# A change to a kernel

A Trainium2 kernel in Tile for eight cores. Each change is traced through the code before it is run; then its result is given, and at the end why.

## The inputs

From the reference program:

~~~python
kernel_name = 'mk_prb_d1_jaxref_r4_607e33'
_drawn_inputs = setup_float32
def setup_float32(seed: int=0):
    np.random.seed(seed)
    _w = jnp.asarray
    def _L0_attn_setup():
        import jax, jax.numpy as jnp
        import numpy as np
        EMBED_DIM = 256
        NUM_HEADS = 16
        HEAD_DIM = EMBED_DIM // NUM_HEADS
        SCALING = HEAD_DIM ** (-0.5)
        key = jax.random.key(0)
        k1, k2, k3, k4, k5 = jax.random.split(key, 5)
        B, S, E, H = (2, 512, EMBED_DIM, NUM_HEADS)
        x = jax.random.normal(k1, (B, S, E), dtype=jnp.float32)
        W_A = jax.random.normal(k2, (H, E), dtype=jnp.float32) * E ** (-0.5)
        W_V = jax.random.normal(k3, (E, E), dtype=jnp.float32) * E ** (-0.5)
        W_O = jax.random.normal(k4, (E, E), dtype=jnp.float32) * E ** (-0.5)
        b_O = jax.random.normal(k5, (E,), dtype=jnp.float32) * 0.01
        return {'x': x, 'W_A': W_A, 'W_V': W_V, 'W_O': W_O, 'b_O': b_O}
    _L0_attn_in = _L0_attn_setup()
    def _L0_ffn_setup():
        import jax, jax.numpy as jnp
        import numpy as np
        B, S, D, E, K = (4, 512, 256, 8, 2)
        H = 4 * D
        key = jax.random.key(0)
        k0, k1, k2, k3 = jax.random.split(key, 4)
        x = jax.random.normal(k0, (B, S, D), dtype=jnp.float32)
        router_w = jax.random.normal(k1, (E, D), dtype=jnp.float32) * 0.02
        w1 = jax.random.normal(k2, (E, H, D), dtype=jnp.float32) * 0.02
        w2 = jax.random.normal(k3, (E, D, H), dtype=jnp.float32) * 0.02
        return {'x': x, 'router_w': router_w, 'w1': w1, 'w2': w2}
    _L0_ffn_in = _L0_ffn_setup()
    _d = {'L0_attn_x': _L0_attn_in['x'], 'L0_attn_W_A': _L0_attn_in['W_A'], 'L0_attn_W_V': _L0_attn_in['W_V'], 'L0_attn_W_O': _L0_attn_in['W_O'], 'L0_attn_b_O': _L0_attn_in['b_O'], 'L0_ffn_router_w': _L0_ffn_in['router_w'], 'L0_ffn_w1': _L0_ffn_in['w1'], 'L0_ffn_w2': _L0_ffn_in['w2']}
    _x0 = _d['L0_attn_x']
    _d['L0_attn_x'] = jax.random.normal(jax.random.fold_in(jax.random.key(0), 1), (4, 1024, 256), dtype=_x0.dtype)
    del _x0
    return _d
def setup_float32(seed=0):
    import zlib
    import numpy as np
    out = dict(_drawn_inputs(seed))
    spreads = {}
    factors = {'L0_attn_W_A': 2.862, 'L0_attn_b_O': 5.825}
    for name, (base, spread) in spreads.items():
        noise = np.random.default_rng([zlib.crc32(name.encode()), seed]).standard_normal(out[name].shape)
        drawn = base * np.exp(spread * noise) if base else spread * noise
        out[name] = jnp.asarray(drawn.astype(out[name].dtype))
    for name, factor in factors.items():
        out[name] = (out[name] * factor).astype(out[name].dtype)
    return out
def setup_inputs():
    return {k: jnp.asarray(v).astype(jnp.bfloat16) for k, v in setup_float32(0).items()}
~~~

## The kernel

This version passes the check below.

~~~python
import concourse.bass as bass
import concourse.tile as tile
from concourse import mybir
from concourse.libnrt import PhysicalAddress, get_dma_mask_from_physical, logical_to_physical_core_id
BF = mybir.dt.bfloat16
F32 = mybir.dt.float32
U32 = mybir.dt.uint32
I32 = mybir.dt.int32
ALU = mybir.AluOpType
ACT = mybir.ActivationFunctionType
AX = mybir.AxisListType
ET = mybir.EngineType
GROUPS = [list(range(8))]
def input_shard_spec():
    return {"L0_attn_x": (("core_a", "core_b"), None, None)}
def kernel(tc, ins, outs):
    nc = tc.nc
    x = ins["L0_attn_x"]
    WA, WV, WO, bO = ins["L0_attn_W_A"], ins["L0_attn_W_V"], ins["L0_attn_W_O"], ins["L0_attn_b_O"]
    RW, W1, W2 = ins["L0_ffn_router_w"], ins["L0_ffn_w1"], ins["L0_ffn_w2"]
    out = outs[0]
    NG = 3
    NJ = (4, 2, 4)
    CAPS = (64, 96)
    PE, DVE, AC, PL, SP = ET.PE, ET.DVE, ET.Activation, ET.Pool, ET.SP
    with (
        tc.tile_pool(name="const", bufs=1) as cp,
        tc.tile_pool(name="work", bufs=1) as wp,
        tc.tile_pool(name="small", bufs=1) as sp,
        tc.tile_pool(name="dram", bufs=1, space=bass.MemoryType.DRAM) as dp,
        tc.tile_pool(name="pmv", bufs=3, space=bass.MemoryType.PSUM) as pmv,
        tc.tile_pool(name="pma", bufs=3, space=bass.MemoryType.PSUM) as pma,
        tc.tile_pool(name="pac", bufs=2, space=bass.MemoryType.PSUM) as pac,
        tc.manual_schedule(engines={PE, DVE, AC, PL}),
    ):
        def pv():
            return pmv.tile([128, 512], F32, name="mv_ps")
        def pa_():
            return pma.tile([128, 512], F32, name="ma_ps")
        def bf(t):
            return t[:].bitcast(BF)
        xb = wp.tile([128, 8, 256], BF, name="xb")
        xv = x[0].rearrange("(b p) f -> p b f", p=128)
        ra = wp.tile([24, 256], BF, name="ra")
        nc.sync.dma_start(out=xb[:, 0:4, :], in_=xv[:, 0:4, :])
        nc.scalar.dma_start(out=xb[:, 4:8, :], in_=xv[:, 4:8, :])
        nc.gpsimd.dma_start(out=ra[0:8, :], in_=RW[:, :])
        nc.gpsimd.dma_start(out=ra[8:24, :], in_=WA[:, :])
        par_t = nc.tensor.partition_id() % 2
        pid = nc.sync.partition_id()
        par_s = pid % 2
        wv_s = wp.tile([128, 256], BF, name="wv_s")
        nc.sync.dma_start(out=wv_s[:], in_=WV[bass.ds(par_s * 128, 128), :])
        w1_s = wp.tile([128, 8, 256], BF, name="w1_s")
        nc.sync.dma_start(out=w1_s[:], in_=W1[bass.ds(pid, 1)].rearrange("o (t p) d -> p (o t) d", p=128))
        w2_s = wp.tile([128, 2, 1024], BF, name="w2_s")
        nc.sync.dma_start(out=w2_s[:], in_=W2[bass.ds(pid, 1)].rearrange("o (t p) h -> p (o t) h", p=128))
        wo_s = wp.tile([128, 2, 256], BF, name="wo_s")
        nc.sync.dma_start(out=wo_s[:], in_=WO[:, :].rearrange("(t p) e -> p t e", p=128))
        bo_s = wp.tile([128, 256], BF, name="bo_s")
        nc.sync.dma_start(out=bo_s[:], in_=bO[:].rearrange("(o f) -> o f", o=1).to_broadcast([128, 256]))
        ones = cp.tile([128, 128], BF, name="ones")
        nc.vector.memset(ones[:], 1.0)
        epst = cp.tile([128, 1], F32, name="epst")
        nc.vector.memset(epst[:], 1e-5)
        par_v = nc.vector.partition_id() % 2
        par_a = nc.scalar.partition_id() % 2
        dummy = sp.tile([128, 1], F32, name="dummy")
        def act_table(fn):
            nc.scalar.activation(dummy[:], epst[:], fn)
        act_table(ACT.Gelu)
        def diag(dt, name, op, base, step, mult):
            t = cp.tile([128, 128], dt, name=name)
            nc.gpsimd.memset(t[:], 1.0)
            nc.gpsimd.affine_select(out=t[:], in_=t[:], compare_op=op, fill=0.0, base=base, pattern=[[step, 128]], channel_multiplier=mult)
            return t
        mhalf = cp.tile([128, 1], F32, name="mhalf")
        nc.vector.memset(mhalf[:], -0.5)
        ident = diag(BF, "ident", ALU.is_equal, 0, -1, 1)
        e8 = cp.tile([128, 8], F32, name="e8")
        nc.gpsimd.iota(e8[:], pattern=[[1, 8]], base=0, channel_multiplier=0, allow_small_or_imprecise_dtypes=True)
        upper = diag(BF, "upper", ALU.is_gt, 0, 1, -1)
        iot = cp.tile([128, 96, 8], BF, name="iot")
        nc.gpsimd.iota(iot[:], pattern=[[1, 96], [0, 8]], base=1, channel_multiplier=0, allow_small_or_imprecise_dtypes=True)
        caps = cp.tile([128, 4, 8], BF, name="caps")
        for k in range(2):
            nc.gpsimd.memset(caps[:, k::2, :], CAPS[k])
        warm = pac.tile([128, 512], F32, name="acc")
        def warm_up(n):
            for _ in range(n):
                nc.tensor.matmul(warm[:, 0:128], lhsT=ones[:], rhs=ones[:], start=True, stop=True)
        warm_up(20)
        SC, VC = nc.scalar.copy, nc.vector.tensor_copy
        row_t = (par_t * 4, 4 - par_t * 4)
        row_v = (par_v * 4, 4 - par_v * 4)
        st = sp.tile([128, 8, 6], F32, name="st")
        mv = sp.tile([128, 8, 2], F32, name="mv")
        rs = sp.tile([128, 8], F32, name="rs")
        def stats(b):
            hf, q = divmod(b, 4)
            nc.vector.bn_stats(st[:, b, :], xb[:, bass.ds(row_v[hf] + q, 1), :])
        def aggr(b):
            nc.vector.bn_aggr(mv[:, b, :], st[:, b, :])
        def rstd(lo, hi):
            nc.gpsimd.tensor_tensor(rs[:, lo:hi], mv[:, lo:hi, 1], epst[:].to_broadcast([128, hi - lo]), op=ALU.add)
            nc.gpsimd.tensor_tensor(rs[:, lo:hi], rs[:, lo:hi], mhalf[:].to_broadcast([128, hi - lo]), op=ALU.pow)
        xT = wp.tile([128, 2, 2, 512], BF, name="xT")
        raT = wp.tile([128, 2, 24], BF, name="raT")
        def x_transposes(tp, hf, dh, c0, qs=range(4)):
            for k, q in enumerate(qs):
                nc.tensor.transpose(tp[:, c0 + k * 128 : c0 + k * 128 + 128], xb[:, bass.ds(row_t[hf] + q, 1), dh * 128 : dh * 128 + 128].rearrange("p o d -> p (o d)"), ident[:])
        tp0, tp1, tp2, rps = bf(pa_()), bf(pv()), bf(pa_()), pa_()
        x_transposes(tp0, 0, 0, 0)
        x_transposes(tp1, 0, 1, 0, (0, 1))
        x_transposes(tp2, 0, 1, 0, (2, 3))
        for dh in range(2):
            nc.tensor.matmul(rps[:, dh * 24 : dh * 24 + 24], lhsT=ra[:, dh * 128 : dh * 128 + 128], rhs=ident[0:24, 0:24], start=True, stop=True)
        SC(xT[:, 0, 0, :], tp0[:, 0:512])
        SC(xT[:, 0, 1, 256:512], tp2[:, 0:256])
        SC(raT[:], rps[:, 0:48].rearrange("p (t n) -> p t n", t=2))
        for b in range(3):
            stats(b)
        VC(xT[:, 0, 1, 0:256], tp1[:, 0:256])
        stats(3)
        for b in range(4):
            aggr(b)
        vsum = sp.tile([128, 1], F32, name="vsum")
        wvc = wp.tile([128, 256], BF, name="wvc")
        nc.scalar.activation(wvc[:], wv_s[:], ACT.Identity, accum_out=vsum[:])
        nc.scalar.mul(vsum[:], vsum[:], -1.0 / 256.0)
        nc.scalar.activation(wvc[:], wv_s[:], ACT.Identity, bias=vsum[:, 0:1])
        warm_up(4)
        lgs = []
        def logits(hf):
            lg = pv()
            for q in range(4):
                for dh in range(2):
                    nc.tensor.matmul(lg[:, q * 24 : q * 24 + 24], lhsT=xT[:, hf, dh, q * 128 : q * 128 + 128], rhs=raT[:, dh, :], start=(dh == 0), stop=(dh == 1))
            if hf == 0:
                for dh in range(2):
                    nc.tensor.matmul(lg[:, 96:120], lhsT=ones[:], rhs=raT[:, dh, :], start=(dh == 0), stop=(dh == 1))
            return lg
        def logits_copy(hf, lg):
            n = 120 if hf == 0 else 96
            lgt = sp.tile([128, 120], F32, name=f"lg{hf}")
            nc.vector.tensor_copy(lgt[:, 0:n], lg[:, 0:n])
            lgs.append(lgt)
        lg0 = logits(0)
        def s48(nm, dt=F32):
            return sp.tile([128, 4, 8], dt, name=nm)
        def bc(ap, shape=(128, 4, 8)):
            return ap.unsqueeze(len(shape) - 1).to_broadcast(list(shape))
        l = s48("l")
        nmr = sp.tile([128, 4], F32, name="nmr")
        mx = s48("mx")
        ix = s48("ix", U32)
        oh = sp.tile([128, 4, 2, 8], F32, name="oh")
        mask = s48("mask", BF)
        rstd(0, 4)
        def route(hf, lg):
            qs = range(2 * hf, 2 * hf + 2)
            sl = slice(2 * hf, 2 * hf + 2)
            lraw = lg[:, 0:96].rearrange("p (q n) -> p q n", q=4)
            nc.vector.tensor_tensor(l[:, sl], lg[:, 96:104].unsqueeze(1).to_broadcast([128, 2, 8]), bc(mv[:, sl, 0], (128, 2, 8)), op=ALU.mult)
            nc.vector.tensor_tensor(l[:, sl], lraw[:, sl, 0:8], l[:, sl], op=ALU.subtract)
            for q in qs:
                nc.vector.max(mx[:, q, :], l[:, q, :])
        def choose(hf):
            qs = range(2 * hf, 2 * hf + 2)
            sl = slice(2 * hf, 2 * hf + 2)
            for q in qs:
                nc.vector.max_index(ix[:, q, :], mx[:, q, :], l[:, q, :])
            nc.vector.tensor_tensor(oh[:, sl], e8[:].unsqueeze(1).unsqueeze(1).to_broadcast([128, 2, 2, 8]), ix[:, sl, 0:2].unsqueeze(3).to_broadcast([128, 2, 2, 8]), op=ALU.is_equal)
            nc.vector.tensor_tensor(mask[:, sl], oh[:, sl, 0, :], oh[:, sl, 1, :], op=ALU.add)
        route(0, lg0)
        choose(0)
        nc.vector.scalar_tensor_tensor(nmr[:], mv[:, 0:4, 0], -1.0, rs[:, 0:4], op0=ALU.mult, op1=ALU.mult)
        logits_copy(0, lg0)
        sw = lgs[0][:, 96:120]
        xn = wp.tile([128, 4, 256], BF, name="xn")
        def xq(par, q):
            return xb[:, bass.ds(par * 4 + q, 1), :]
        w1T = wp.tile([128, 2, 1024], BF, name="w1T")
        def w1_trans(dh):
            tp = bf(pa_())
            for t in range(8):
                nc.tensor.transpose(tp[:, t * 128 : t * 128 + 128], w1_s[:, t, dh * 128 : dh * 128 + 128], ident[:])
            return tp
        w1p = w1_trans(0)
        SC(w1T[:, 0, :], w1p[:])
        tpx = bf(pa_())
        for dh in range(2):
            x_transposes(tpx, 1, dh, dh * 512)
        wvT = wp.tile([128, 2, 128], BF, name="wvT")
        tp = bf(pv())
        for u in range(2):
            nc.tensor.transpose(tp[:, u * 128 : u * 128 + 128], wvc[:, u * 128 : u * 128 + 128], ident[:])
        SC(wvT[:].rearrange("p t n -> p (t n)"), tp[:, 0:256])
        w1p = w1_trans(1)
        vps = {}
        def make_v(hf):
            vps[hf] = pac.tile([128, 512], F32, name="acc")
            for q in range(4):
                for dh in range(2):
                    nc.tensor.matmul(vps[hf][:, q * 128 : q * 128 + 128], lhsT=xT[:, hf, dh, q * 128 : q * 128 + 128], rhs=wvT[:, dh, :], start=(dh == 0), stop=(dh == 1))
        for q in range(2):
            nc.scalar.activation(xn[:, q : q + 1, :], xq(par_a, q), ACT.Identity, bias=nmr[:, q : q + 1], scale=rs[:, q : q + 1])
        nc.scalar.copy(xT[:, 1, :, :].rearrange("p t n -> p (t n)"), tpx[:])
        ppp = pv()
        posm = s48("posm", BF)
        def count(hf):
            c, q = hf * 16, hf * 2
            nc.tensor.matmul(ppp[:, c : c + 16], lhsT=upper[:], rhs=mask[:, q : q + 2, :], start=True, stop=False, skip_group_check=True)
            nc.tensor.matmul(ppp[:, c + 8 : c + 16], lhsT=ones[:], rhs=mask[:, q, :], start=False, stop=True, skip_group_check=True)
            if hf == 1:
                for k in range(2):
                    nc.tensor.matmul(ppp[:, 32:40], lhsT=ones[:], rhs=mask[:, k, :], start=(k == 0), stop=(k == 1), skip_group_check=True)
        def place(hf):
            sl = slice(hf * 2, hf * 2 + 2)
            nc.vector.scalar_tensor_tensor(posm[:, sl], ppp[:, hf * 16 : hf * 16 + 16].rearrange("p (q e) -> p q e", e=8), 1.0, mask[:, sl], op0=ALU.add, op1=ALU.mult)
        count(0)
        make_v(0)
        place(0)
        P = wp.tile([128, 4, 96, 8], BF, name="P")
        def blocks(g):
            return (1, 3) if g == 1 else (g, g + 1)
        def slots(g):
            return slice(0, 64) if g % 2 == 0 else slice(64, 96)
        def build_P(g):
            sl = slots(g)
            for q in blocks(g):
                nc.vector.tensor_tensor(P[:, q, sl, :], iot[:, sl, :], posm[:, q : q + 1, :].to_broadcast([128, sl.stop - sl.start, 8]), op=ALU.is_equal)
        xs = [wp.tile([128, 8, 2, 16 * NJ[g]], BF, name=f"xs{g}") for g in range(NG)]
        xr = [wp.tile([128, 8, 2, 16 * NJ[g]], BF, name=f"xr{g}") for g in range(NG)]
        ys = [wp.tile([128, NJ[g], 256], BF, name=f"y{g}") for g in range(NG)]
        yr = [wp.tile([128, NJ[g], 256], BF, name=f"yr{g}") for g in range(NG)]
        attR = wp.tile([128, 512], BF, name="attR")
        every = [wp.tile([128, 8, 256], BF, name=f"every{q}") for q in range(4)]
        with tc.collective(replica_groups=GROUPS, shared_outs=[t[:] for t in (*xr, *yr, attR, *every)], sems=17) as cc:
            def p2p(sends, engines=()):
                for arm in tc.SwitchCoreId([PL, *engines]):
                    r = arm.logical % 8
                    chip = [logical_to_physical_core_id(arm.logical - r + k, arm.node_id_4) for k in range(8)]
                    masks = [get_dma_mask_from_physical(p, arm.pa.phys) for p in chip]
                    for sem, dst, src, target, after in sends:
                        if target is None:
                            after(r, masks)
                            continue
                        if target(r) == r:
                            after(r, masks)
                            continue
                        phys = chip[target(r)]
                        pa = PhysicalAddress.from_phys(phys, node_id=arm.node_id_4)
                        mask = get_dma_mask_from_physical(arm.pa.phys, phys)
                        cc.remote_dma(dst(r), src, remote_sem=sem(mask), pid=pa.pnc, routing_id=pa.rid, dma_engine_mask=mask)
                        after(r, masks)
            def dispatch(g, engs, after=None):
                n = 128 * NJ[g]
                pss = [pa_() if engs[dh] is SC else pv() for dh in range(2)]
                sl = slots(g)
                for q in blocks(g):
                    for dh in range(2):
                        nc.tensor.matmul(pss[dh][:, 0:n], lhsT=xn[:, q, dh * 128 : dh * 128 + 128], rhs=P[:, q, sl, :], start=(q == blocks(g)[0]), stop=(q == blocks(g)[-1]))
                for dh in range(2):
                    engs[dh](xs[g][:, :, dh, :], pss[dh][:, 0:n].rearrange("p (s e) -> p e s", e=8))
                if after:
                    after()
                inc = cc.remote_dma_broadcast_einops(
                    xr[g][:].rearrange("p r t s -> p r (t s)"), xs[g][:].rearrange("p r t s -> p r (t s)"), remote_sem=cc.sems[g], rearrange="R P S F -> S P R F")
                cc.wait_inc(cc.sems[g], inc, acquire=[xr[g][:]])
            build_P(0)
            route(1, lgs[0])
            dispatch(0, (VC, SC), lambda: SC(w1T[:, 1, :], w1p[:]))
            choose(1)
            w2T = wp.tile([128, 8, 256], BF, name="w2T")
            def w2_trans(k, eng):
                tp = bf(pa_() if eng is SC else pv())
                for hb in range(4):
                    for dh in range(2):
                        h0 = (k * 4 + hb) * 128
                        nc.tensor.transpose(tp[:, hb * 256 + dh * 128 : hb * 256 + dh * 128 + 128], w2_s[:, dh, h0 : h0 + 128], ident[:])
                eng(w2T[:, k * 4 : k * 4 + 4, :].rearrange("p t n -> p (t n)"), tp[:])
            woT = wp.tile([128, 2, 256], BF, name="woT")
            def wo_trans():
                tp = bf(pv())
                for u in range(2):
                    fo = (par_t * 128, 128 - par_t * 128)[u]
                    for t in range(2):
                        nc.tensor.transpose(tp[:, u * 256 + t * 128 : u * 256 + t * 128 + 128], wo_s[:, t, bass.ds(fo, 128)], ident[:])
                nc.vector.tensor_copy(woT[:].rearrange("p t n -> p (t n)"), tp[:, 0:512])
            flip = diag(BF, "flip", ALU.is_equal, -127, 1, 1)
            identF = diag(F32, "identF", ALU.is_equal, 0, -1, 1)
            zb = dp.tile([72, 128], BF, name="zb")
            onesF = cp.tile([72, 128], F32, name="onesF")
            nc.gpsimd.memset(onesF[:], 1.0)
            same = cp.tile([72, 72], F32, name="same")
            nc.gpsimd.memset(same[:], 1.0)
            for base, sgn in ((0, 1), (7, -1)):
                nc.gpsimd.affine_select(out=same[:], in_=same[:], compare_op=ALU.is_ge, fill=0.0, base=base, pattern=[[-9 * sgn, 8], [0, 9]], channel_multiplier=sgn)
            pi = cp.tile([128, 1], I32, name="pi")
            nc.gpsimd.iota(pi[:], pattern=[[0, 1]], base=0, channel_multiplier=1)
            slot = cp.tile([128, 6], F32, name="slot")
            nc.gpsimd.iota(slot[:], pattern=[[16, 6]], base=1, channel_multiplier=0, allow_small_or_imprecise_dtypes=True)
            pf = cp.tile([128, 1], F32, name="pf")
            make_v(1)
            count(1)
            place(1)
            build_P(2)
            for q in (2, 3):
                nc.vector.tensor_scalar(xn[:, q : q + 1, :], xq(par_v, q), mv[:, q, 0:1], rs[:, q : q + 1], op0=ALU.subtract, op1=ALU.mult)
            lg1 = logits(1)
            logits_copy(1, lg1)
            w2_trans(0, SC)
            w2_trans(1, SC)
            spill = sp.tile([128, 8], F32, name="spill")
            shift = sp.tile([128, 8], F32, name="shift")
            nc.vector.tensor_scalar(spill[:], ppp[:, 32:40], float(CAPS[0]), 0.0, op0=ALU.subtract, op1=ALU.max)
            nc.vector.scalar_tensor_tensor(shift[:], posm[:, 3, :], float(CAPS[0]), spill[:], op0=ALU.is_gt, op1=ALU.mult)
            nc.vector.tensor_tensor(posm[:, 3, :], posm[:, 3, :], shift[:], op=ALU.add)
            wo_trans()
            stats(4)
            stats(5)
            stats(6)
            stats(7)
            for b in range(4, 8):
                aggr(b)
            rstd(4, 8)
            hT = [wp.tile([128, 8, 128 * NJ[g]], BF, name=f"hT{g}") for g in range(NG)]
            def ffn1(g, hb):
                ps = pa_()
                n = 128 * NJ[g]
                for dh in range(2):
                    nc.tensor.matmul(ps[:, 0:n], lhsT=w1T[:, dh, hb * 128 : hb * 128 + 128], rhs=xr[g][:, :, dh, :], start=(dh == 0), stop=(dh == 1))
                nc.scalar.activation(hT[g][:, hb, :].rearrange("p (j r a) -> p r j a", j=NJ[g], r=8), ps[:, 0:n].rearrange("p (r j a) -> p r j a", r=8, j=NJ[g]), ACT.Gelu)
            ffn1(0, 0)
            ffn1(0, 1)
            dispatch(2, (VC, VC))
            build_P(1)
            ovf = s48("ovf", BF)
            nc.vector.tensor_tensor(ovf[:], posm[:], caps[:], op=ALU.is_gt)
            ffn1(0, 2)
            ffn1(0, 3)
            zlo = sp.tile([128, 2, 4, 8], F32, name="zlo")
            zf = sp.tile([128, 8, 9], F32, name="zf")
            for hf in range(2):
                nc.vector.tensor_tensor(zlo[:, hf], sw[:, bass.ds(par_v * 8 + 8, 8)].unsqueeze(1).to_broadcast([128, 4, 8]), bc(mv[:, hf * 4 : hf * 4 + 4, 0]), op=ALU.mult)
            for hf in range(2):
                zraw = lgs[hf][:, 0:96].rearrange("p (q n) -> p q n", q=4)[:, :, bass.ds(par_v * 8 + 8, 8)]
                nc.vector.tensor_tensor(zlo[:, hf], zraw, zlo[:, hf], op=ALU.subtract)
            for hf in range(2):
                rsr = rs[:, hf * 4 : hf * 4 + 4][:, ::-1]
                nc.vector.tensor_tensor(zf[:].rearrange("p h b -> p b h")[:, bass.ds(row_v[1 - hf], 4), :], zlo[:, hf, ::-1, :], bc(rsr), op=ALU.mult)
            nc.vector.tensor_copy(zf[:, :, 8], zf[:, :, 7])
            ffn1(0, 4)
            ffn1(0, 5)
            dispatch(1, (VC, VC))
            ffn1(0, 6)
            zt = pv()
            nc.tensor.matmul(zt[0:72, 0:128], lhsT=zf[:].rearrange("p h b -> p (h b)"), rhs=identF[:], start=True, stop=True)
            zts = sp.tile([72, 128], F32, name="zts")
            nc.vector.tensor_copy(zts[:], zt[0:72, 0:128])
            zm = sp.tile([72, 1], F32, name="zm")
            nc.vector.tensor_reduce(zm[:], zts[:], axis=AX.X, op=ALU.max)
            ffn1(0, 7)
            def send_y(g, sem, sl):
                inc = cc.remote_dma_broadcast_einops(yr[g][:, sl], ys[g][:, sl], remote_sem=cc.sems[sem], rearrange="R (S a) j f -> S (R a) j f")
                cc.wait_inc(cc.sems[sem], inc, acquire=[yr[g][:, sl]])
            def ffn2(g, j):
                ps = pv()
                for hb in range(8):
                    nc.tensor.matmul(ps[:, 0:256], lhsT=hT[g][:, hb, j * 128 : j * 128 + 128], rhs=w2T[:, hb, :], start=(hb == 0), stop=(hb == 7))
                nc.vector.tensor_copy(ys[g][:, j, :], ps[:, 0:256])
                if j == NJ[g] - 1 and g < 2:
                    send_y(g, 4 + g, slice(0, NJ[g]))
            act_table(ACT.Exp)
            ovs = sp.tile([1, 9], F32, name="ovs")
            ovn = sp.tile([1, 9], I32, name="ovn")
            def flag_overflow():
                ps = pa_()
                nc.tensor.matmul(ps[0:1, 0:32], lhsT=ones[:, 0:1], rhs=ovf[:], start=True, stop=True)
                nc.vector.tensor_reduce(ovs[:, 0:8], ps[0:1, 0:32].rearrange("p (q e) -> p e q", q=4), axis=AX.X, op=ALU.max)
                nc.vector.tensor_reduce(ovs[:, 8:9], ps[0:1, 0:32], axis=AX.X, op=ALU.max)
                nc.vector.tensor_copy(ovn[:], ovs[:])
            real = sp.tile([72, 1], F32, name="real")
            nc.vector.tensor_reduce(real[:], same[:], axis=AX.X, op=ALU.max)
            gate = s48("gate")
            nc.vector.tensor_tensor(gate[:], l[:], bc(mx[:, :, 0]), op=ALU.subtract)
            nc.vector.tensor_tensor(gate[:], gate[:], bc(rs[:, 0:4]), op=ALU.mult)
            ffn2(0, 0)
            zt2 = pa_()
            nc.tensor.matmul(zt2[0:1, 0:72], lhsT=zm[:], rhs=identF[0:72, 0:72], start=True, stop=True)
            zm8 = sp.tile([1, 8], F32, name="zm8")
            nc.vector.tensor_reduce(zm8[:], zt2[0:1, 0:72].rearrange("p (h b) -> p h b", b=9), axis=AX.X, op=ALU.max)
            zm72 = sp.tile([1, 8, 9], F32, name="zm72")
            nc.vector.tensor_scalar(zm72[:], zm8[:].unsqueeze(2).to_broadcast([1, 8, 9]), -0.25, None, op0=ALU.mult)
            flag_overflow()
            ffn2(0, 1)
            zt3 = pa_()
            nc.tensor.matmul(zt3[0:72, 0:1], lhsT=zm72[:].rearrange("p h b -> p (h b)"), rhs=identF[0:1, 0:1], start=True, stop=True)
            zn = sp.tile([72, 1], F32, name="zn")
            nc.vector.tensor_copy(zn[:], zt3[0:72, 0:1])
            ze = sp.tile([72, 128], F32, name="ze")
            zs = sp.tile([72, 1], F32, name="zs")
            nc.scalar.activation(ze[:], zts[:], ACT.Exp, bias=zn[:, 0:1], scale=0.25, accum_out=zs[:])
            nc.scalar.activation(gate[:], gate[:], ACT.Exp)
            zsb = wp.tile([72, 128], BF, name="zsb")
            nc.vector.tensor_scalar(zsb[:], ze[:, ::-1], real[:, 0:1], None, op0=ALU.mult)
            zsel = sp.tile([72, 8], F32, name="zsel")
            nc.vector.tensor_scalar(zsel[:], same[:, ::9], zs[:, 0:1], None, op0=ALU.mult)
            zfull = zb[:]
            nc.sync.dma_start(out=zb[:], in_=zsb[:])
            T = [wp.tile([128, 2, 1024], BF, name=f"T{i}") for i in range(4)]
            for i in range(4):
                src = bass.AP(zfull.tensor, zfull.offset + i * 2 * 1152, [[1, 128], [1152, 2], [1, 1024]])
                nc.sync.dma_start(out=T[i][:], in_=src)
            act_table(ACT.Gelu)
            v = wp.tile([128, 8, 128], BF, name="v")
            def scale_v(hf):
                nc.vector.tensor_tensor(v[:, bass.ds(row_v[hf], 4), :], vps[hf][:].rearrange("p (q f) -> p q f", q=4), bc(rs[:, hf * 4 : hf * 4 + 4], (128, 4, 128)), op=ALU.mult)
            ffn2(0, 2)
            ffn2(0, 3)
            zt4 = pa_()
            nc.tensor.matmul(zt4[:, 0:8], lhsT=onesF[:], rhs=zsel[:], start=True, stop=True)
            zr = sp.tile([128, 8], F32, name="zr")
            nc.vector.reciprocal(zr[:], zt4[:, 0:8])
            for hf in range(2):
                scale_v(hf)
            for hb in range(8):
                ffn1(1, hb)
            ssum = sp.tile([128, 4], F32, name="ssum")
            nc.vector.tensor_reduce(ssum[:], gate[:], axis=AX.X, op=ALU.add)
            nc.vector.reciprocal(ssum[:], ssum[:])
            nc.vector.tensor_tensor(gate[:], gate[:], mask[:], op=ALU.mult)
            nc.vector.tensor_tensor(gate[:], gate[:], bc(ssum[:]), op=ALU.mult)
            nc.vector.tensor_single_scalar(pi[:], pi[:], 15, op=ALU.bitwise_and)
            nc.vector.tensor_copy(pf[:], pi[:])
            nc.vector.tensor_scalar(slot[:], slot[:], pf[:, 0:1], None, op0=ALU.add)
            posb = sp.tile([128, 4, 128], BF, name="posb")
            gatb = sp.tile([128, 4, 128], BF, name="gatb")
            for src, dst in ((posm, posb), (gate, gatb)):
                nc.gpsimd.tensor_copy(dst[:].rearrange("p q (e a) -> p (q e) a", a=16), src[:].rearrange("p q e -> p (q e)").unsqueeze(2).to_broadcast([128, 32, 16]))
            par_p = nc.gpsimd.partition_id() % 2
            xres = wp.tile([128, 4, 256], F32, name="xres")
            nc.gpsimd.tensor_tensor(xres[:], xb[:, bass.ds(par_p * 4, 4), :], bo_s[:].unsqueeze(1).to_broadcast([128, 4, 256]), op=ALU.add)
            posT = wp.tile([128, 512], F32, name="posT")
            gatT = wp.tile([128, 512], F32, name="gatT")
            def transpose_pg():
                for src, dst in ((posb, posT), (gatb, gatT)):
                    ps = pv()
                    for q in range(4):
                        nc.tensor.matmul(ps[:, q * 128 : q * 128 + 128], lhsT=src[:, q, :], rhs=ident[:], start=True, stop=True)
                    nc.vector.tensor_copy(dst[:], ps[:])
            PgT = wp.tile([128, 2, 6, 256], BF, name="PgT")
            def overflow():
                flag = nc.values_load(ovn[:, 8:9], engines=(PE, DVE, AC, SP, PL), min_val=0, max_val=1024)
                with tc.If(flag > 0):
                    xnT = wp.tile([128, 2, 512], BF, name="o_xnT")
                    a1 = wp.tile([128, 8, 256], BF, name="o_w1")
                    a2 = wp.tile([128, 2, 1024], BF, name="o_w2")
                    a1T = wp.tile([128, 2, 1024], BF, name="o_w1T")
                    a2T = wp.tile([128, 8, 256], BF, name="o_w2T")
                    ah = wp.tile([128, 8, 512], BF, name="o_h")
                    og = sp.tile([128, 4, 8], F32, name="o_g")
                    nc.vector.tensor_tensor(og[:], gate[:], ovf[:], op=ALU.mult)
                    tp = bf(pv())
                    for dh in range(2):
                        for q in range(4):
                            nc.tensor.transpose(tp[:, dh * 512 + q * 128 : dh * 512 + q * 128 + 128], xn[:, q, dh * 128 : dh * 128 + 128], ident[:])
                    nc.vector.tensor_copy(xnT[:].rearrange("p t n -> p (t n)"), tp[:])
                    with tc.For_i(0, 8, 1) as e:
                        hit = nc.values_load(ovn[:, bass.ds(e, 1)], engines=(PE, DVE, AC, SP, PL), min_val=0, max_val=1024)
                        with tc.If(hit > 0):
                            nc.sync.dma_start(out=a1[:], in_=W1[bass.ds(e, 1)].rearrange("o (t p) d -> p (o t) d", p=128))
                            nc.sync.dma_start(out=a2[:], in_=W2[bass.ds(e, 1)].rearrange("o (t p) h -> p (o t) h", p=128))
                            for dh in range(2):
                                tp = bf(pv())
                                for t in range(8):
                                    nc.tensor.transpose(tp[:, t * 128 : t * 128 + 128], a1[:, t, dh * 128 : dh * 128 + 128], ident[:])
                                nc.vector.tensor_copy(a1T[:, dh, :], tp[:])
                            for k in range(2):
                                tp = bf(pv())
                                for hb in range(4):
                                    for dh in range(2):
                                        h0 = (k * 4 + hb) * 128
                                        nc.tensor.transpose(tp[:, hb * 256 + dh * 128 : hb * 256 + dh * 128 + 128], a2[:, dh, h0 : h0 + 128], ident[:])
                                nc.vector.tensor_copy(a2T[:, k * 4 : k * 4 + 4, :].rearrange("p t n -> p (t n)"), tp[:])
                            for hb in range(8):
                                ps = pv()
                                for dh in range(2):
                                    nc.tensor.matmul(ps[:], lhsT=a1T[:, dh, hb * 128 : hb * 128 + 128], rhs=xnT[:, dh, :], start=(dh == 0), stop=(dh == 1))
                                nc.scalar.activation(ah[:, hb, :], ps[:], ACT.Gelu)
                            for q in range(4):
                                ps = pv()
                                for hb in range(8):
                                    nc.tensor.matmul(ps[:, 0:256], lhsT=ah[:, hb, q * 128 : q * 128 + 128], rhs=a2T[:, hb, :], start=(hb == 0), stop=(hb == 7))
                                nc.vector.scalar_tensor_tensor(xres[:, q, :], ps[:, 0:256], og[:, q, bass.ds(e, 1)], xres[:, q, :], op0=ALU.mult, op1=ALU.add)
            def build_PgT(hf, j):
                lo = 0 if j < 4 else 128
                sl = slice(hf * 256 + lo, hf * 256 + 256)
                nc.vector.scalar_tensor_tensor(PgT[:, hf, j, lo:256], posT[:, sl], slot[:, j : j + 1], gatT[:, sl], op0=ALU.is_equal, op1=ALU.mult)
            att_sb = wp.tile([128, 8, 128], BF, name="att_sb")
            at = {}
            def attn(h):
                hh, h4 = divmod(h, 4)
                if h4 == 0:
                    at[hh] = pac.tile([128, 512], F32, name="acc")
                atv = at[hh][:].rearrange("p (h q d) -> p h q d", h=4, q=8)
                for k in range(7, -1, -1):
                    nc.tensor.matmul(atv[:, h4, k:8, :], lhsT=T[h // 2][:, h % 2, 896 - k * 128 : 1024 - k * 128], rhs=v[:, 0 : 8 - k, h * 16 : h * 16 + 16], start=(k == 7), stop=(k == 0), skip_group_check=True)
                if h4 == 3:
                    nc.vector.tensor_tensor(att_sb[:, :, hh * 64 : hh * 64 + 64].rearrange("p q (h d) -> p h q d", d=16), atv, zr[:, hh * 4 : hh * 4 + 4].unsqueeze(2).unsqueeze(3).to_broadcast([128, 4, 8, 16]), op=ALU.mult)
            attO = wp.tile([128, 512], BF, name="attO")
            attS = wp.tile([128, 512], BF, name="attS")
            def att_finish():
                tp = bf(pv())
                for b in range(8):
                    nc.tensor.transpose(tp[:, b * 128 : b * 128 + 128], att_sb[:, b, :], flip[:])
                nc.vector.tensor_copy(attS[:], tp[:, bass.ds(512 - par_v * 512, 512)])
                nc.scalar.copy(attO[:], tp[:, bass.ds(par_a * 512, 512)])
                p2p([(lambda m: cc.sems[8], lambda r: attR[:], attS[:], lambda r: r ^ 1, lambda r, m: cc.wait_inc(cc.sems[8], 16, acquire=[attR[:]]))])
            oq = [wp.tile([128, 256], BF, name=f"o{q}") for q in range(4)]
            fin = {}
            def comb_att(q):
                fin[q] = pac.tile([128, 512], F32, name="acc")
                for u, a in enumerate((attO, attR)):
                    nc.tensor.matmul(fin[q][:, 0:256], lhsT=a[:, q * 128 : q * 128 + 128], rhs=woT[:, u, :], start=(u == 0), stop=False)
            def comb_ffn(q):
                hf, k = divmod(q, 2)
                tiles = [(2 * hf, j, j) for j in range(4)]
                if k:
                    tiles += [(1, 0, 4), (1, 1, 5)]
                for g, j, t in tiles:
                    nc.tensor.matmul(fin[q][:, 0:256], lhsT=PgT[:, hf, t, k * 128 : k * 128 + 128], rhs=yr[g][:, j, :], start=False, stop=((g, j, t) == tiles[-1]))
            ov = out.rearrange("b (r q p) f -> q p (b r) f", q=4, p=128)
            def finish(q):
                nc.vector.tensor_tensor(oq[q][:], fin[q][:, 0:256], xres[:, q, :], op=ALU.add)
            def width(mask):
                return bin(mask).count("1")
            def own(q):
                def write(r, masks):
                    if r == 0:
                        nc.sync.dma_start(out=ov[q][:, 0, :], in_=oq[q][:])
                return None, None, None, None, write
            def others(q):
                links, wide = cc.sems[9 + 2 * q : 11 + 2 * q], 16
                def sem(mask):
                    return links[0] if width(mask) == wide else links[1]
                def write(r, masks):
                    if r == 0:
                        for k in range(2):
                            ranks = [i for i in range(1, 8) if (width(masks[i]) != wide) == k]
                            if ranks:
                                cc.wait_inc(links[k], sum(width(masks[i]) for i in ranks), acquire=[every[q][:, i, :] for i in ranks])
                            while ranks:
                                n = 1
                                while ranks[n:] and ranks[n] == ranks[0] + n:
                                    n += 1
                                sl = slice(ranks[0], ranks[0] + n)
                                nc.sync.dma_start(out=ov[q][:, sl], in_=every[q][:, sl])
                                ranks = ranks[n:]
                return sem, lambda r: every[q][:, r, :], oq[q][:], lambda r: 0, write
            def complete(q):
                comb_att(q)
                comb_ffn(q)
                finish(q)
            for hb in range(5):
                ffn1(2, hb)
                if hb in (1, 3):
                    ffn2(1, hb // 2)
                if hb == 1:
                    transpose_pg()
                    for j in range(6):
                        build_PgT(0, j)
            for h in range(8):
                attn(h)
                if h < 3:
                    build_PgT(1, h)
            for hb in range(5, 8):
                ffn1(2, hb)
            def y_send(*a):
                return None, None, None, None, lambda r, masks: send_y(*a)
            att_finish()
            build_PgT(1, 3)
            ffn2(2, 0)
            build_PgT(1, 4)
            ffn2(2, 1)
            build_PgT(1, 5)
            overflow()
            complete(0)
            ffn2(2, 2)
            ffn2(2, 3)
            p2p([own(0), others(0), y_send(2, 6, slice(0, 3)), y_send(2, 7, slice(3, 4))], [SP])
            complete(1)
            comb_att(2)
            comb_ffn(2)
            finish(2)
            comb_att(3)
            comb_ffn(3)
            finish(3)
            p2p([own(1), own(2), others(1), others(2), own(3), others(3)], [SP])
~~~

## The check

Each version is built for the chip and then run in the instruction-level simulator with its race detector on. The run must end, and the outputs must be finite and agree with the reference within bounds. A version can fail by a data race, a semaphore race, a deadlock, NaN or inf, wrong values, a read of memory that it has not written, or a refusal by the build. The simulator fills memory that was never written with NaN and refuses most reads of bytes that still belong to an earlier tile. Tile gives a tile its slot at its first write; tiles of one tag take their slots in the order in which the code first writes them, while other ready work may be reordered; a deadlock over slots is found when the kernel is built.

## Change 1, to the kernel above

~~~diff
--- before.py
+++ after.py
@@ -21,7 +21,7 @@
     out = outs[0]
     NG = 3
     NJ = (4, 2, 4)
-    CAPS = (64, 96)
+    CAPS = (36, 76)
     PE, DVE, AC, PL, SP = ET.PE, ET.DVE, ET.Activation, ET.Pool, ET.SP
     with (
         tc.tile_pool(name="const", bufs=1) as cp,
@@ -222,6 +222,15 @@
         make_v(0)
         place(0)
         P = wp.tile([128, 4, 96, 8], BF, name="P")
+        capx = cp.tile([128, 4, 8], BF, name="capx")
+        ok = cp.tile([128, 4, 8], BF, name="ok")
+        posc = cp.tile([128, 4, 8], BF, name="posc")
+        for k in range(2):
+            nc.vector.memset(capx[:, k::2, :], CAPS[k])
+        def mkposc(sl):
+            nc.vector.tensor_tensor(ok[:, sl], posm[:, sl], capx[:, sl], op=ALU.is_le)
+            nc.vector.tensor_tensor(posc[:, sl], posm[:, sl], ok[:, sl], op=ALU.mult)
+        mkposc(slice(0, 4))
         def blocks(g):
             return (1, 3) if g == 1 else (g, g + 1)
         def slots(g):
@@ -229,7 +238,7 @@
         def build_P(g):
             sl = slots(g)
             for q in blocks(g):
-                nc.vector.tensor_tensor(P[:, q, sl, :], iot[:, sl, :], posm[:, q : q + 1, :].to_broadcast([128, sl.stop - sl.start, 8]), op=ALU.is_equal)
+                nc.vector.tensor_tensor(P[:, q, sl, :], iot[:, sl, :], posc[:, q : q + 1, :].to_broadcast([128, sl.stop - sl.start, 8]), op=ALU.is_equal)
         xs = [wp.tile([128, 8, 2, 16 * NJ[g]], BF, name=f"xs{g}") for g in range(NG)]
         xr = [wp.tile([128, 8, 2, 16 * NJ[g]], BF, name=f"xr{g}") for g in range(NG)]
         ys = [wp.tile([128, NJ[g], 256], BF, name=f"y{g}") for g in range(NG)]
@@ -302,29 +311,30 @@
             slot = cp.tile([128, 6], F32, name="slot")
             nc.gpsimd.iota(slot[:], pattern=[[16, 6]], base=1, channel_multiplier=0, allow_small_or_imprecise_dtypes=True)
             pf = cp.tile([128, 1], F32, name="pf")
+            wo_trans()
+            w2_trans(0, SC)
             make_v(1)
+            lg1 = logits(1)
             count(1)
-            place(1)
-            build_P(2)
-            for q in (2, 3):
-                nc.vector.tensor_scalar(xn[:, q : q + 1, :], xq(par_v, q), mv[:, q, 0:1], rs[:, q : q + 1], op0=ALU.subtract, op1=ALU.mult)
-            lg1 = logits(1)
-            logits_copy(1, lg1)
-            w2_trans(0, SC)
             w2_trans(1, SC)
-            spill = sp.tile([128, 8], F32, name="spill")
-            shift = sp.tile([128, 8], F32, name="shift")
-            nc.vector.tensor_scalar(spill[:], ppp[:, 32:40], float(CAPS[0]), 0.0, op0=ALU.subtract, op1=ALU.max)
-            nc.vector.scalar_tensor_tensor(shift[:], posm[:, 3, :], float(CAPS[0]), spill[:], op0=ALU.is_gt, op1=ALU.mult)
-            nc.vector.tensor_tensor(posm[:, 3, :], posm[:, 3, :], shift[:], op=ALU.add)
-            wo_trans()
             stats(4)
             stats(5)
+            logits_copy(1, lg1)
             stats(6)
             stats(7)
             for b in range(4, 8):
                 aggr(b)
             rstd(4, 8)
+            place(1)
+            build_P(2)
+            for q in (2, 3):
+                nc.vector.tensor_scalar(xn[:, q : q + 1, :], xq(par_v, q), mv[:, q, 0:1], rs[:, q : q + 1], op0=ALU.subtract, op1=ALU.mult)
+            spill = sp.tile([128, 8], F32, name="spill")
+            shift = sp.tile([128, 8], F32, name="shift")
+            nc.vector.tensor_scalar(spill[:], ppp[:, 32:40], 64.0, 0.0, op0=ALU.subtract, op1=ALU.max)
+            nc.vector.scalar_tensor_tensor(shift[:], posm[:, 3, :], 64.0, spill[:], op0=ALU.is_gt, op1=ALU.mult)
+            nc.vector.tensor_tensor(posm[:, 3, :], posm[:, 3, :], shift[:], op=ALU.add)
+            mkposc(slice(3, 4))
             hT = [wp.tile([128, 8, 128 * NJ[g]], BF, name=f"hT{g}") for g in range(NG)]
             def ffn1(g, hb):
                 ps = pa_()
@@ -334,10 +344,6 @@
                 nc.scalar.activation(hT[g][:, hb, :].rearrange("p (j r a) -> p r j a", j=NJ[g], r=8), ps[:, 0:n].rearrange("p (r j a) -> p r j a", r=8, j=NJ[g]), ACT.Gelu)
             ffn1(0, 0)
             ffn1(0, 1)
-            dispatch(2, (VC, VC))
-            build_P(1)
-            ovf = s48("ovf", BF)
-            nc.vector.tensor_tensor(ovf[:], posm[:], caps[:], op=ALU.is_gt)
             ffn1(0, 2)
             ffn1(0, 3)
             zlo = sp.tile([128, 2, 4, 8], F32, name="zlo")
@@ -351,9 +357,12 @@
                 rsr = rs[:, hf * 4 : hf * 4 + 4][:, ::-1]
                 nc.vector.tensor_tensor(zf[:].rearrange("p h b -> p b h")[:, bass.ds(row_v[1 - hf], 4), :], zlo[:, hf, ::-1, :], bc(rsr), op=ALU.mult)
             nc.vector.tensor_copy(zf[:, :, 8], zf[:, :, 7])
+            dispatch(2, (VC, VC))
+            build_P(1)
+            ovf = s48("ovf", BF)
+            nc.vector.tensor_tensor(ovf[:], posm[:], caps[:], op=ALU.is_gt)
             ffn1(0, 4)
             ffn1(0, 5)
-            dispatch(1, (VC, VC))
             ffn1(0, 6)
             zt = pv()
             nc.tensor.matmul(zt[0:72, 0:128], lhsT=zf[:].rearrange("p h b -> p (h b)"), rhs=identF[:], start=True, stop=True)
@@ -362,6 +371,7 @@
             zm = sp.tile([72, 1], F32, name="zm")
             nc.vector.tensor_reduce(zm[:], zts[:], axis=AX.X, op=ALU.max)
             ffn1(0, 7)
+            dispatch(1, (VC, VC))
             def send_y(g, sem, sl):
                 inc = cc.remote_dma_broadcast_einops(yr[g][:, sl], ys[g][:, sl], remote_sem=cc.sems[sem], rearrange="R (S a) j f -> S (R a) j f")
                 cc.wait_inc(cc.sems[sem], inc, acquire=[yr[g][:, sl]])
@@ -437,7 +447,7 @@
             nc.vector.tensor_scalar(slot[:], slot[:], pf[:, 0:1], None, op0=ALU.add)
             posb = sp.tile([128, 4, 128], BF, name="posb")
             gatb = sp.tile([128, 4, 128], BF, name="gatb")
-            for src, dst in ((posm, posb), (gate, gatb)):
+            for src, dst in ((posc, posb), (gate, gatb)):
                 nc.gpsimd.tensor_copy(dst[:].rearrange("p q (e a) -> p (q e) a", a=16), src[:].rearrange("p q e -> p (q e)").unsqueeze(2).to_broadcast([128, 32, 16]))
             par_p = nc.gpsimd.partition_id() % 2
             xres = wp.tile([128, 4, 256], F32, name="xres")
~~~

### Trace

1. The diff, hunk by hunk.
 - `CAPS` goes from (64, 96) to (36, 76). It feeds `caps`, a bf16 [128,4,8] tile, and the new `capx`.
 - New SBUF tiles `capx`, `ok`, `posc` appear in pool `const`. `mkposc(sl)` is defined and called once with `slice(0, 4)`, after `place(0)`.
 - `build_P` now compares `iot` with `posc` instead of `posm`.
 - `wo_trans`, `w2_trans(0)`, `logits(1)`, `count(1)`, the stats, `place(1)`, `build_P(2)`, the `xn` rows and the spill lines are reordered. The literal 64.0 replaces `CAPS[0]`, and `mkposc(slice(3, 4))` is added. Tags `mv_ps` and `ma_ps` and `ppp` are affected.
 - `dispatch(2)`, `build_P(1)` and `ovf` move below the `zf` lines.
 - `dispatch(1)` moves below `ffn1(0, 7)`.
 - `posb` is filled from `posc`.

2. Constants. `caps[:, k::2, :]` gets 36 for q = 0, 2 and 76 for q = 1, 3. Both are exact in bf16. `capx` is set by DVE memsets with the same strides, so all 32 columns are written before `mkposc` reads them. `ovf = posm > caps` and `ok = posm <= capx` are complementary. The slot ranges stay 0..64 and 64..96, and the largest cap 76 lies inside 96. The spill threshold must equal the slot width of the even groups, 64, and the literal keeps it. No fault here.

3. Legality and space. The new operands are bf16 SBUF tiles [128,4,8] on DVE, start partition 0, 64 bytes a partition each before padding. Growth is small, and the inputs begin in one quadrant, so the Trainium skill's VectorE warning on two SBUF inputs in different quadrants does not apply.

4. Who writes what `mkposc(slice(0, 4))` reads? It reads `posm[:, 0:4]` in both instructions. The only writers of `posm` are `place(hf)`, with `sl = slice(hf * 2, hf * 2 + 2)`, and the later shift of q = 3. `place(0)` writes q = 0 and 1. `place(1)` writes q = 2 and 3, and stands far below, after `rstd(4, 8)`. `posm` comes from `s48("posm", BF)`, without a memset.
 On DVE the code order is: `place(0)`, the two `capx` memsets, `ok` over q = 0..3, `posc` over q = 0..3, `build_P(0)`. The engines are under `tc.manual_schedule(engines={PE, DVE, AC, PL})`, so DVE keeps that order. Besides, no writer of `posm[:, 2:4]` stands earlier, so no dependency can hold the read back for one.
 Question: could the first call really touch q = 2, 3? The slice is 0:4 in `posm[:, sl]`, so yes: 16 of 32 elements per partition are never written at that moment. The read is certain on every core and schedule.

5. What follows from the values. For q = 2, NaN <= 36 gives 0, and NaN * 0 gives NaN in `posc`. Is it repaired later? The only other call is `mkposc(slice(3, 4))`, which refreshes q = 3 alone. q = 2 is never recomputed after `place(1)`.
 `build_P(2)` runs `for q in blocks(2)`, that is q = 2 and 3. It follows `place(1)`, but it reads `posc`, and `mkposc(slice(3, 4))` comes after it. So both rows compare `iot` with the stale contents; with NaN the equality is 0 everywhere, and P for slots 0..64 of q = 2, 3 is all zero. `dispatch(2)` would send zeros for the second half.
 `posb` for q = 2 also takes NaN. In `transpose_pg` the products with zeros of `ident` spread NaN over `posT[:, 256:384]`. `build_PgT(1, j)` compares that with `slot`, giving 0. So even past the bad read, experts' rows for 256 of the 512 tokens would be lost or wrong, and NaN would stand in intermediate tiles.

6. Is there a slot deadlock from the moved PE work, which would be found earlier, at the build? Tag `mv_ps` has 3 slots. The first writes run: `tp1`, `lg0`, the `wvT` transpose, `ppp`, the `dispatch(0)` tile, the `wo_trans` tile, `lg1`. `ppp` is held until the spill line reads columns 32:40, which needs `count(1)`, and that follows `logits(1)` on PE. Does `lg1` need the slot of `ppp`? Slots are taken from those free. The other two hold the `dispatch(0)` tile, read by the DVE copy in `dispatch(0)`, and the `wo_trans` tile, read by the next DVE copy. `choose(1)` lies between them and waits on nothing PE issues later. Either release arrives before `lg1` must start, so `count(1)` is reached.
 `dispatch(2)` then takes two tiles after `lg1` has been copied and `ppp` read. `zt` and the two tiles of `dispatch(1)` follow copies that DVE has already issued ahead of them. No cycle.

7. Tags `ma_ps` and `acc`. `w2_trans(0)` and `(1)` each release through one ACT copy, and ACT meets them in the same order as PE: the `dispatch(0)` copy, the `w1T` copy, then the two `w2T` copies. `make_v(1)` takes the third `acc`; `warm` is finished after `warm_up(4)`. That closes.

8. PSUM content of `ppp`. `count(1)` opens with `start=True` in columns 16:32 of the bank used by `count(0)`. The clear takes bits, not data, as the Trainium skill's PSUM page states, and `place(0)` reads data already complete. Columns 32:40 start their own group after columns 16:32 have closed. No partial sum is lost.

9. Other moved readers. `zlo` needs `lgs[1]`, copied after `stats(5)`, and `rs[:, 4:8]` from `rstd(4, 8)`: both precede it. `ovf` follows the shift of q = 3. `dispatch(1)` reads `P[:, 1]` and `P[:, 3]` over 64..96, built after the refresh of q = 3; `xn` q = 1, 3 are written earlier. `sems[1]` is waited on in `dispatch(1)` before `ffn1(1, ...)` reads `xr[1]`. These close.

10. Forecast. The certain and earliest event is the first `mkposc(slice(0, 4))` reading `posm[:, 2:4]` before any write. The NaN intermediates and the empty second-half dispatch come after it. The build shows no slot cycle that would come sooner. The forecast is a failure by a read of unwritten memory, with NaN in an intermediate the nearest alternative.

Verdict before the run: it reads memory that it has not written, or goes out of bounds (chance of passing: 3 in 100).

### Result

The version read memory that it had not written, or went out of bounds.

~~~text
concourse.bass_interp.WorkerFailure: Worker process crashed during simulation: 1 (exit code 1), 2 (exit code 1), 3 (exit code 1), 4 (exit code 1), 5 (exit code 1), 6 (exit code 1), 7 (exit code 1), 8 (exit code 1)
Worker 1 raised RuntimeError: Attempt to read data for sbuf tensor posm_291 (id: 39) accessed memory that's partially uninitialized
(The other workers' errors are in this exception's `raised`, and on stderr.)
~~~

## Trying a fix

Step 4 found this: the partially uninitialized `posm_291` of worker 1's message is `posm` at `mkposc(slice(0, 4))`, before `place(1)`. Step 5 adds the stale `posc` rows. Each half must be clamped after its own `place`, the second before `build_P(2)`; the refresh of q = 3 stays.

~~~diff
--- before.py
+++ after.py
@@ -231,5 +231,5 @@
             nc.vector.tensor_tensor(ok[:, sl], posm[:, sl], capx[:, sl], op=ALU.is_le)
             nc.vector.tensor_tensor(posc[:, sl], posm[:, sl], ok[:, sl], op=ALU.mult)
-        mkposc(slice(0, 4))
+        mkposc(slice(0, 2))
         def blocks(g):
             return (1, 3) if g == 1 else (g, g + 1)
@@ -327,4 +327,5 @@
             rstd(4, 8)
             place(1)
+            mkposc(slice(2, 4))
             build_P(2)
             for q in (2, 3):
~~~

Both clamps now read only rows that DVE has written, and `build_P(2)` gets current positions. Positions up to 64 are untouched by the shift, and q = 3 is refreshed before `build_P(1)`. No tile or slot is added. The remaining risk is the overflow branch: a cap of 36 on about 32 tokens per expert and block makes it likely to run, which may show a second fault. Chance of passing: 83 in 100.

The patched version passed the check.

The run confirms that the unwritten read is gone and that nothing behind it fails the check; the patched version was not run on a chip. The patch cures the fault: each half of `posc` is computed from written rows. It gives up nothing of the change. The check does not show whether the overflow branch ran. By the code (not run), calling `mkposc` for the half's rows at the end of `place(hf)`, with its definition, its tiles and the `capx` memsets above `place(0)` and the refresh of q = 3 kept, would serve as well.

## Why change 1 failed

The deciding rule, that a read of unwritten memory fails, comes from the stated check. Before change 1 `build_P` read `posm` directly, each row after its `place`, which protected these lines.

A chip would be harmed too (not run): by the code, `posc` for q = 2 is never recomputed, and `build_P(2)` reads q = 2 and 3 as computed from leftover bytes, so dispatch of those tokens depends on garbage.

The trace in hindsight. The forecast was right. Step 4 decided it, setting `slice(0, 4)` against the two rows that `place(0)` writes. Step 9 says "`sems[1]` is waited on in `dispatch(1)`". In truth `cc.wait_inc` there executes nothing: it declares the count, and the later reads of `xr[1]`, named in `acquire=`, wait for it; the ordering that the step concludes still holds. Step 9 also says that `zlo` needs `rs[:, 4:8]`; the `zlo` lines read `mv`, and it is the `zf` lines that read `rs`, still after `rstd(4, 8)`. Step 7 says that ACT meets the copies "in the same order as PE", but PE writes the second `w1_trans` tile before the `dispatch(0)` tile, and ACT copies them the other way round; tag `ma_ps` has 3 slots and ACT copies the first `w1_trans` tile and `tpx` before both, so the `dispatch(0)` tile does not need the slot of the second `w1_trans` tile, and no cycle follows. The failing version reached the simulator, so its build finished, and the patched version passed; the slot doubts of steps 6 and 7 are settled for both. The values followed in step 5 beyond the first read were not run.

To carry over. When a helper that transforms a tile is called on a wider slice than the producer has filled so far, list each row's writer, and check that every row the call reads is written before the call. A row that is written again later must also be recomputed after that writer, before the next use that needs the new values.
